# A change to a kernel

A Trainium2 kernel in raw Bass. Each change is traced through the code before it is run; then its result is given, and at the end why.

## The inputs

From the reference program:

~~~python
kernel_name = 'mk_metaformer_d2_conv_nchw128_r4_430bcb'
~~~

The reference program's inputs, by name, type and shape:

~~~text
x: float32 [8, 32, 16, 16]
L0_conv_freq_weights: float32 [32]
L0_conv_wq: float32 [32, 32]
L0_conv_bq: float32 [32]
L0_conv_wk: float32 [32, 32]
L0_conv_bk: float32 [32]
L0_conv_wv: float32 [32, 32]
L0_conv_bv: float32 [32]
L0_conv_wo: float32 [32, 32]
L0_conv_bo: float32 [32]
L0_ffn_ffn_w1: float32 [33, 19, 32, 128]
L0_ffn_ffn_b1: float32 [33, 19, 128]
L0_ffn_ffn_w2: float32 [33, 19, 128, 32]
L0_ffn_ffn_b2: float32 [33, 19, 32]
L0_ffn_wq: float32 [33, 19, 32, 32]
L0_ffn_wk: float32 [33, 19, 32, 32]
L0_ffn_wv: float32 [33, 19, 32, 32]
L0_ffn_wo: float32 [33, 19, 32, 32]
L0_ffn_attn_mask: bool [33, 19]
L0_ffn_ffn_mask: bool [33, 19]
L1_conv_w_off: float32 [54, 32, 3, 3]
L1_conv_b_off: float32 [54]
L1_conv_w: float32 [32, 32, 3, 3]
L1_conv_b: float32 [32]
L1_conv_gamma: float32 [32]
L1_conv_beta: float32 [32]
L1_ffn_gate_w: float32 [16, 32]
L1_ffn_gate_b: float32 [16]
L1_ffn_weight1: float32 [16, 33, 128]
L1_ffn_weight2: float32 [16, 129, 32]
~~~

## The kernel

This version passes the check below. Parts that the changes do not touch are left out, as marked.

~~~python
import concourse.bass as bass
from concourse import mybir
from contextlib import ExitStack
import numpy as np
B, C, H, W = 8, 32, 16, 16
N = H * W
P = 128
BP = P // C
J = B // BP
F = J * N
NH = N // P
STEPS, OPS = 33, 19
HID = 128
DG, K = 2, 3
TAPS = K * K
CG = C // DG
GK = DG * TAPS
# ... lines 18 to 26 stand in the diff
WINBANK = (5, 1)
WROWS = 8
SROWS = 4
NSTART = H + 1
MID = (SROWS - 1) / 2
SBLK = 2 * W
KBG = TAPS * BP * DG
# ... lines 34 to 41 stand in the diff
XROWS = SROWS + H + 4
K3 = 3
f32 = mybir.dt.float32
i32 = mybir.dt.int32
u32 = mybir.dt.uint32
ALU = mybir.AluOpType
ACT = mybir.ActivationFunctionType
AX = mybir.AxisListType
def constants():
# ... lines 51 to 53 left out
    cols["center"] = np.eye(P) - cols["mean"]
# ... lines 55 to 78 left out
def step_codes():
    return np.broadcast_to(4 * np.arange(STEPS)[None, :] - NONE, (OPS, STEPS)).astype(np.float32)
class Chain:
    def __init__(self, eng, sem):
        self.eng, self.sem, self.n = eng, sem, 0
# ... lines 84 to 87 left out
def metaformer_kernel(nc, a, out):
# ... lines 89 to 91 left out
    def sb(name, shape, dt=f32):
        return ctx.enter_context(nc.sbuf_tensor(name, shape, dt))
    sems = {}
    def sem(name):
        if name not in sems:
            sems[name] = ctx.enter_context(nc.semaphore(name))
        return sems[name]
    with ctx:
        cst = sb("cst", [P, NCST])
        NFIRST = CA["eps"][1]
        def const(name):
            return cst[:, CA[name][0]:CA[name][1]]
        ident, meanm, center, fold, ones, repl = (
            const(n) for n in ("ident", "mean", "center", "fold", "ones", "repl"))
        zero = cst[:, CA["base"][1] - 1:CA["base"][1]]
# ... lines 107 to 112 stand in the diff
        a4s = sb("a4s", [P, 4, C])
        a4t = sb("a4t", [P, 4, P])
        r4 = sb("r4", [P, 4, P])
        acol = sb("acol", [P, 4])
        bvrow = sb("bvrow", [P, C])
        q_sb = sb("q_sb", [P, F])
        k_sb = sb("k_sb", [P, F])
        v_sb = sb("v_sb", [P, J * NH, P])
        negmax = sb("negmax", [P, B, NH])
        att = sb("att", [P, F])
        masks = sb("masks", [OPS, 2, STEPS], i32)
        codes = sb("codes", [OPS, STEPS])
        table = sb("table", [OPS, 2, STEPS + TPAD])
        nexts_op = sb("nexts_op", [OPS, STEPS + 1], i32)
        nexts = sb("nexts", [1, OPS * (STEPS + 1)], i32)
        top = sb("top", [1, 8])
        topi = sb("topi", [1, 8], u32)
        rs4 = sb("rs4", [P, 4, C])
        w1 = sb("w1", [P, 2, HID])
        w2b1 = sb("w2b1", [HID, 2, C + 1])
        b2 = sb("b2", [P, 2])
# ... lines 134 to 142 left out
        xwin = sb("xwin", [P, J, XROWS, W])
# ... lines 144 to 158 left out
        probs = smatT[:, :, :, :, :].rearrange("p r k g n -> p (r k g n)")[:, 0:4 * F].rearrange(
            "p (r h m) -> p r h m", r=4, h=NH)
        probsT = early[:, 0:B * F].rearrange("p (r h m) -> p r h m", r=B, h=NH)
        relu = smatT[:, :, :, :, :].rearrange("p r k g n -> p (r k g n)")[:, 0:BP * F].rearrange(
# ... lines 163 to 166 left out
        bn = sb("bn", [P, 9])
# ... lines 168 to 179 left out
        rest = sb("rest", [P, N])
        pm = sb("pm", [P, N])
        pmT = sb("pmT", [P, NH, P])
        ut = sb("ut", [P, J * NH, P])
        pooled = sb("pooled", [P, E, BP, J])
        stacked = sb("stacked", [P, E // BP, BP, B])
        hid = sb("hid", [HID, E * B])
        eo = sb("eo", [P, BP, C])
        eoT = sb("eoT", [P, C])
# ... lines 189 to 195 stand in the diff
        for n in ATT:
            sem("r_" + n)
        loop_sems = range(sem(LOOP[0]).num, sem("r_" + ATT[-1]).num + 1)
        assert len(loop_sems) == len(LOOP) + len(ATT)
        for n in ("l_pick", "go_pe", "go_act", "go_sp", "clear_pe", "clear_act"):
            sem(n)
        load_sems = []
        for p in range(2):
            first = sem("l_w1_%d" % p).num
            sem("l_w2_%d" % p)
            sem("l_b2_%d" % p)
            load_sems.append(range(first, sem("l_attn_w_%d" % p).num + 1))
            assert len(load_sems[p]) == 4
        block = ctx.enter_context(nc.Block())
        def dr(name):
            return a[name]
        def every_pair(ap):
            return ap.unsqueeze(0).broadcast_to([BP, *ap.shape])
# ... lines 214 to 216 left out
        def att_pe(pe, px, weights, u_half=None, clock=None):
            S = lambda n: sem(px + n)
            wq_, wk_, wv_, wo_ = weights
            def project(bank, w, j):
                nc.tensor.matmul(ps[:, bank, 0:N], w, u[:, j * N:(j + 1) * N], start=True, stop=True).then_inc(S("proj"), 1)
            def scores(ts):
                for h in range(NH):
                    for t in ts:
                        j, bp = t // BP, t % BP
                        rows, q0 = slice(C * bp, C * bp + C), j * N + h * P
# ... lines 227 to 270 left out
            else:
                for bank, w in ((0, wq_), (2, wk_)):
                    nc.tensor.matmul(ps[:, bank, :], w, u[:, :], start=True, stop=True).then_inc(S("proj"), 1)
# ... lines 274 to 311 left out
        def att_act(act, px, bk):
# ... lines 313 to 330 left out
            def reciprocals(j):
                half = slice(j * N, j * N + N)
                act.wait_ge(S("su"), j + 1)
                total = ps[:, 4, 0:N] if j and px == "a_" else ps[:, 2, half]
                nc.scalar.activation(rstd[:, half], total, ACT.Ln).then_inc(S("ln"), 1)
                act.wait_ge(S("ln"), j + 1)
                nc.scalar.activation(rstd[:, half], rstd[:, half], ACT.Exp, scale=-1.0).then_inc(S("re"), 1)
# ... lines 338 to 348 left out
        def table_step(link, t):
            am, fm_ = masks[:, 0, :], masks[:, 1, :]
            t0, t1 = table[:, 0, :], table[:, 1, :]
            if t == 0:
                link.eng.wait_ge(sem("ld_m"), 48)
                link(nc.vector.memset(table[:, :, STEPS:], 0.0))
                link(nc.vector.tensor_tensor(t1[:, 0:STEPS], am, fm_, ALU.max))
                link(nc.vector.scalar_tensor_tensor(out=t0[:, 0:STEPS], in0=am, scalar=2.0, in1=codes[:, :],
                                                    op0=ALU.mult, op1=ALU.add))
            elif t == 1:
                link(nc.vector.tensor_tensor(t0[:, 0:STEPS], t0[:, 0:STEPS], fm_, ALU.add))
                link(nc.vector.tensor_tensor(t0[:, 0:STEPS], t0[:, 0:STEPS], t1[:, 0:STEPS], ALU.mult))
            elif t < 5:
                for n in (2 * (t - 2), 2 * (t - 2) + 1):
                    d, (src_, dst) = 1 << n, ((t0, t1) if n % 2 == 0 else (t1, t0))
                    link(nc.vector.tensor_tensor(dst[:, 0:STEPS], src_[:, 0:STEPS], src_[:, d:d + STEPS], ALU.min))
            elif t == 5:
                nc.vector.tensor_scalar(nexts_op[:, :], t0[:, 0:STEPS + 1], float(NONE), None,
                                        ALU.add).then_inc(sem("table_op"), 1)
        def att_dve(dve, px, bq, bv, between=None):
            S = lambda n: sem(px + n)
            def queries(j, count):
                half = slice(j * N, j * N + N)
                dve.wait_ge(S("proj"), count)
                nc.vector.tensor_scalar(q_sb[:, half], ps[:, 0, 0:N] if halves else ps[:, 0, half], bq, QSCALE,
                                        ALU.add, ALU.mult).then_inc(S("q"), 1)
# ... lines 375 to 382 left out
            def attended(j):
                half = slice(j * N, j * N + N)
                dve.wait_ge(S("av"), j + 1)
                dve.wait_ge(S("re"), j + 1)
                nc.vector.tensor_tensor(att[:, half], ps[:, 3 if j else 7, 0:N], rstd[:, half],
                                        ALU.mult).then_inc(S("att"), 1)
            halves = px == "a_"
            queries(0, 1)
            if between:
                between()
# ... lines 393 to 400 left out
            else:
                nc.vector.tensor_tensor(v_sb[:, :, :].rearrange("p i (g c) -> p (i g) c", c=C),
                                        ps[:, 7, :].rearrange("p (i c) -> p i c", c=C),
                                        bv.unsqueeze(1).broadcast_to([P, J * NH * BP, C]),
                                        ALU.add).then_inc(S("v"), 1)
# ... lines 406 to 411 left out
            attended(0)
            attended(1)
        def keep_clock(n, bank, weights=meanm, data=cst[:, 0:N]):
            for _ in range(n):
                nc.tensor.matmul(ps[:, bank, 0:N], weights, data, start=True, stop=True)
        def keep_long(n, bank):
            for _ in range(n):
                nc.tensor.matmul(ps[:, bank, :], meanm, cst[:, 0:2 * N], start=True, stop=True)
# ... lines 420 to 431 stand in the diff
                nc.tensor.matmul(ps[:, VBANK[j], 0:N], meanm, sq[:, j * N:(j + 1) * N],
                                 start=True, stop=True).then_inc(sem("norm_var"), 1)
            keep_clock(fills, bank)
        def norm_act(act, i, eps, shift=0.0):
            for j in range(J):
                act.wait_ge(sem("norm_c"), J * (i - 1) + j + 1)
                nc.scalar.activation(sq[:, j * N:(j + 1) * N], ps[:, CBANK[j], 0:N], ACT.Square, bias=shift).then_inc(sem("norm_sq"), 1)
            for j in range(J):
                half = slice(j * N, j * N + N)
                act.wait_ge(sem("norm_var"), J * (i - 1) + j + 1)
                nc.scalar.activation(rstd[:, half], ps[:, VBANK[j], 0:N], ACT.Ln, bias=eps).then_inc(sem("norm_ln"), 1)
                act.wait_ge(sem("norm_ln"), J * (i - 1) + j + 1)
                nc.scalar.activation(rstd[:, half], rstd[:, half], ACT.Exp, scale=-0.5).then_inc(sem("norm_rstd"), 1)
        def norm_dve(dve, i, j):
            dve.wait_ge(sem("norm_rstd"), J * (i - 1) + j + 1)
            return ps[:, CBANK[j], 0:N], rstd[:, j * N:(j + 1) * N]
        def recurrent(eng, body):
            cur = eng.alloc_register("cur")
            op = eng.alloc_register("op")
# ... lines 451 to 460 stand in the diff
                eng.reg_add(at, at, cur)
                ati = eng.snap(at, min_val=0, max_val=OPS * (STEPS + 1) - 1)
                eng.load(code, nexts[0:1, bass.ds(ati, 1)])
                eng.reg_alu(cur, code, 2, ALU.logical_shift_right)
# ... lines 465 to 504 stand in the diff
                    sem("l_w1_%d" % p), 16)
# ... lines 506 to 522 stand in the diff
                pe.sem_clear(sem("clear_pe"))
            def attention(self, pe, wi, p):
# ... lines 525 to 532 stand in the diff
                for g in range(BP):
                    rows = slice(C * g, C * g + C)
                    nc.tensor.matmul(ps[:, g, :], w1[rows, p, :], u[rows, :],
                                     start=True, stop=True).then_inc(sem("l_hid"), 1)
                pe.wait_ge(sem("l_w2_%d" % p), 16)
                pe.wait_ge(sem("l_b2_%d" % p), 16)
                pe.wait_ge(sem("l_rc"), 1)
                nc.tensor.matmul(ps[0:1, 5, 0:C], rcol[:, :], w2, start=True, stop=False)
                nc.tensor.matmul(ps[0:1, 5, 0:C], b2[0:C, p:p + 1], ident[0:C, 0:C],
                                 start=False, stop=True).then_inc(sem("l_col"), 1)
                for g in range(BP):
                    pe.wait_ge(sem("l_relu_dve" if g % 2 else "l_relu_act"), g // 2 + 1)
                    last = nc.tensor.matmul(ps[C * g:C * g + C, 4, :], w2, relu[:, g, :],
# ... lines 546 to 570 stand in the diff
                for g in (0, 2):
                    act.wait_ge(sem("l_hid"), g + 1)
# ... lines 573 to 590 stand in the diff
                for g in range(BP):
                    rows = slice(C * g, C * g + C)
                    last = nc.vector.tensor_copy(r4[rows, :, rows], rs4[rows, :, :])
                last.then_inc(sem("r_w"), 1)
                att_dve(dve, "r_", zero, None)
# ... lines 596 to 602 stand in the diff
                    nc.vector.tensor_scalar(relu[:, g, :], ps[:, g, :], w2b1[:, p, C:C + 1], 0.0,
                                            ALU.add, ALU.max).then_inc(sem("l_relu_dve"), 1)
# ... lines 605 to 641 stand in the diff
            link(nc.vector.max_index(topi[:, :], top[:, :], ps[0:1, 5, 0:OPS]))
            dve.sem_inc(sem("go_sp"), 1)
            dve.sem_inc(sem("go_pe"), 1)
            dve.sem_inc(sem("go_act"), 1)
        def by_fit(eng, fit_run, wide_run):
            eng.wait_ge(sem("c_fit"), 1)
            fits = eng.alloc_register("fits")
            eng.load(fits, fiti[0:1, 0:1])
            with eng.If_cmp(fits, 0, "IS_NE"):
                fit_run(eng)
            with eng.If_cmp(fits, 0, "IS_EQ"):
# ... lines 653 to 687 left out
        def relu_later(act, jh):
            act.wait_ge(sem("p_ax"), jh)
            nc.scalar.activation(tx[:, jh, :, :], tx[:, jh, :, :], ACT.Relu, bias=1.0, scale=-1.0).then_inc(sem("p_tx"), 1)
        def sigmoid_mask(dve, link, jh):
            dve.wait_ge(sem("c_me"), jh + 1)
            m = msk[:, jh, :]
            link(nc.vector.tensor_scalar(m, m, 1.0, None, ALU.add))
            link(nc.vector.reciprocal(m, m))
        def row_weights(dve, jh):
# ... lines 697 to 700 left out
            nc.vector.scalar_tensor_tensor(out=ty[:, jh, :, :], in0=disty[:, jh, :, :], scalar=-1.0 if jh else 1.0,
                                           in1=msk[:, jh, :].unsqueeze(2).broadcast_to([P, KBG, SROWS]),
                                           op0=ALU.mult, op1=ALU.mult).then_inc(sem("s_ty"), 1)
        def tent_y(act):
# ... lines 705 to 708 left out
            nc.scalar.activation(d, d, ACT.Relu, bias=1.0, scale=-1.0).then_inc(sem("s_ay"), 1)
# ... lines 710 to 712 left out
        def relu_x(act):
            act.wait_ge(sem("s_ax"), 1)
            nc.scalar.activation(tx[:, 0, :, :], distx[:, :, :], ACT.Relu, bias=1.0, scale=-1.0).then_inc(sem("s_tx"), 1)
        def window_transposes(jh, bank, part=range(12)):
            j, t0 = jh // NH, -SROWS if jh % NH == 0 else 5
            for i in part:
                t = t0 + i
                n = 2 * SROWS if t + SROWS < NSTART else SROWS
                rows = xwin[:, j, SROWS + t:SROWS + t + n, :].rearrange("p r c -> p (r c)")
                last = nc.tensor.transpose(ps[0:n * W, bank + i // 4, (i % 4) * P:(i % 4 + 1) * P], rows, ident)
            return last
        def keep_windows(copy, jh, bank, done):
            got = ps[:, bank:bank + 3, :].rearrange("p b (s x) -> p (b s) x", x=P)
            for g in range(DG):
                rows, chans = slice(64 * g, 64 * g + 64), slice(CG * g, CG * g + CG)
# ... lines 728 to 736 left out
        def step_weights(n, part=slice(0, K3)):
            jh, ki = n // K, n % K
            count = part.stop - part.start
            us = slice(BP * DG * (K * ki + part.start), BP * DG * (K * ki + part.stop))
            shape = [P, count * BP * DG, SROWS, W]
            return nc.vector.tensor_tensor(
                smat[:, n % 3, BP * part.start:BP * part.stop, :].rearrange("p u (g r c) -> p (u g) r c", g=DG, c=W),
                ty[:, jh, us, :].unsqueeze(3).broadcast_to(shape), tx[:, jh, us, :].unsqueeze(2).broadcast_to(shape),
                ALU.mult)
# ... lines 746 to 765 left out
        def fit_act(act):
# ... lines 767 to 772 left out
            for n in range(NSTEP):
# ... lines 774 to 777 left out
                bank = 3 * (n % 2)
                nc.scalar.activation(smatT[:, n % 2, :, :, :].rearrange("p k g n -> p (k g n)"),
                                     ps[:, bank:bank + 3, :].rearrange("p b n -> p (b n)"),
# ... lines 781 to 790 left out
        def fit_pe(pe):
            def transposes(n):
                bank = 3 * (n % 2)
# ... lines 794 to 797 left out
                for u in range(K * BP):
                    if n == 0 and u % BP == 0:
                        pe.wait_ge(sem("f_w0"), u // BP + 1)
                    last = nc.tensor.transpose(ps[:, bank + u // BP, (u % BP) * P:(u % BP + 1) * P],
                                               smat[:, n % 3, u, :], ident)
                last.then_inc(sem("f_tr"), 1)
            def products(n):
# ... lines 805 to 809 left out
                for blk in range(P // SBLK):
                    cols = slice(blk * SBLK, (blk + 1) * SBLK)
# ... lines 812 to 826 left out
            keep_clock(2, 0)
# ... lines 828 to 837 left out
        def wide_dve(dve):
# ... lines 839 to 845 left out
            for jh in range(J * NH):
                o = om[:, jh, 0, :].rearrange("p (k b g) -> p k b g", b=BP, g=DG)
                link(nc.vector.tensor_tensor(
                    o, o, const("widen").rearrange("p (k g) -> p k g", g=DG).unsqueeze(2).broadcast_to([P, TAPS, BP, DG]),
                    ALU.add))
# ... lines 851 to 855 left out
            for n, (jh, ki, g, w_) in enumerate(WIDE):
                if n % WJH == 0:
                    if jh:
                        sigmoid_mask(dve, link, jh)
                    for w in range(2):
# ... lines 861 to 866 left out
                        link(nc.vector.tensor_tensor(tyw[:, w, jh, :, :], distw[:, w, :, :],
                                                     msk[:, jh, :].unsqueeze(2).broadcast_to(shape), ALU.mult))
# ... lines 869 to 872 left out
                us = slice(K * BP * ki, K * BP * (ki + 1))
# ... lines 874 to 876 left out
                nc.vector.tensor_tensor(smat[:, n % 3, :, :].rearrange("p u (r c) -> p u r c", c=W),
                                        rows.unsqueeze(3).broadcast_to(shape), colw.unsqueeze(2).broadcast_to(shape),
                                        ALU.mult).then_inc(sem("w_w"), 1)
# ... lines 880 to 882 left out
        def wide_act(act):
# ... lines 884 to 893 left out
            for n, (jh, ki, g, w_) in enumerate(WIDE):
                if n % WJH == 0:
                    for w in range(2):
# ... lines 897 to 900 left out
                        nc.scalar.activation(d, d, ACT.Relu, bias=1.0, scale=-1.0).then_inc(sem("w_ay"), 1)
# ... lines 902 to 907 left out
        def wide_pe(pe):
            pe.wait_ge(sem("f_xta"), DG * (J * NH - 1))
            for j in range(J):
                for w in range(2):
                    last = nc.tensor.transpose(
                        ps[:, 2 + j, w * P:(w + 1) * P],
                        xwin[:, j, XTOP + WROWS * w:XTOP + WROWS * w + WROWS, :].rearrange("p r c -> p (r c)"), ident)
# ... lines 915 to 949 left out
        def _(sp):
            for j in range(J):
                sp.dma_start(x[:, j * N:(j + 1) * N], dr("x")[:, j * N:(j + 1) * N]).then_inc(sem("ld_x%d" % j), 16)
            sp.dma_start(a4[:, :, :], every_pair(dr("L0_conv_w4"))).then_inc(sem("ld_a"), 16)
            sp.dma_start(acol[:, :], every_pair(dr("L0_conv_col"))).then_inc(sem("ld_a"), 16)
            sp.dma_start(bvrow[:, :], dr("L0_conv_bv").partition_broadcast(P)).then_inc(sem("ld_a"), 16)
            sp.dma_start(masks[:, 0, :], dr("L0_ffn_attn_mask")).then_inc(sem("ld_m"), 16)
            sp.dma_start(masks[:, 1, :], dr("L0_ffn_ffn_mask")).then_inc(sem("ld_m"), 16)
            sp.dma_start(codes[:, :], dr("codes")).then_inc(sem("ld_m"), 16)
            sp.wait_ge(sem("table_op"), 1)
            sp.dma_start(nexts[0:1, :].rearrange("a (o s) -> a o s", o=OPS), nexts_op[:, :]).then_inc(sem("table"), 16)
            sp.wait_ge(sem("table"), 16)
            recurrent(sp, SPBody())
            for j in range(J):
                half = slice(j * N, j * N + N)
                sp.wait_ge(sem("out_ready"), j + 1)
                sp.dma_start(out[:, half], fin[:, half]).then_inc(sem("stored"), 16)
            sp.wait_ge(sem("stored"), 16 * J)
        @block.gpsimd
        def _(pool):
# ... lines 970 to 974 left out
            pool.dma_start(woff_n[:, :], dr("L1_conv_w_off").rearrange("o c a b -> o (c a b)")).then_inc(sem("ld_c"), 16)
            pool.dma_start(wc_n[:, :], dr("L1_conv_w").rearrange("o c a b -> o (c a b)")).then_inc(sem("ld_c"), 16)
            pool.dma_start(gw_n[:, :], dr("L1_ffn_gate_w")).then_inc(sem("ld_c"), 16)
            pool.dma_start(boff[:, :], dr("L1_conv_b_off").partition_broadcast(P)).then_inc(sem("ld_c"), 16)
            pool.dma_start(ccol[:, :], every_pair(dr("L1_conv_col"))).then_inc(sem("ld_d"), 16)
            pool.dma_start(gb[:, :], dr("L1_ffn_gate_b").rearrange("(e k) -> e k", k=1).unsqueeze(1).broadcast_to(
                [E, B, 1])).then_inc(sem("ld_d"), 16)
            w1_ = dr("L1_ffn_weight1").rearrange("(q g) d h -> g d q h", g=BP)
            for g in range(BP):
                pool.dma_start(ew1[C * g:C * g + C, :, :], w1_[g, 0:C, :, :]).then_inc(sem("ld_d"), 16)
            pool.dma_start(eb1[:, :], dr("L1_ffn_weight1")[:, C, :]).then_inc(sem("ld_d"), 16)
            w2_ = dr("L1_ffn_weight2").rearrange("e h o -> h e o")
            pool.dma_start(ew2[:, :, :], w2_[0:HID, :, :]).then_inc(sem("ld_d"), 16)
            pool.dma_start(eb2[:, :], dr("L1_ffn_weight2")[:, HID, :]).then_inc(sem("ld_d"), 16)
            pool.wait_ge(sem("b_u"), 3)
            nc.gpsimd.memset(xwin[:, :, 0:XTOP, :], 0.0).then_inc(sem("zero_x"), 1)
            nc.gpsimd.memset(xwin[:, :, XTOP + H:, :], 0.0).then_inc(sem("zero_x"), 1)
            nc.gpsimd.memset(xt[:, :, :, :, :], 0.0).then_inc(sem("zero_x"), 1)
            for g in range(DG):
                other = slice(CG * (1 - g), CG * (1 - g) + CG)
                nc.gpsimd.memset(xtw[:, :, g, :, :, other], 0.0).then_inc(sem("zero_x"), 1)
            tents_pool(pool)
        @block.scalar
        def _(act):
            act.dma_start(cst[:, 0:NFIRST], dr("cst")[:, 0:NFIRST]).then_inc(sem("ld_norm"), 16)
            act.dma_start(cst[:, NFIRST:], dr("cst")[:, NFIRST:]).then_inc(sem("ld_cst"), 16)
# ... lines 1001 to 1008 left out
            for g in range(BP):
                rows = slice(C * g, C * g + C)
# ... lines 1011 to 1020 left out
            def exp_mask(jh):
                act.wait_ge(sem("c_oms"), jh + 1)
                nc.scalar.activation(msk[:, jh, :], om[:, jh, 2, :], ACT.Exp, scale=-1.0).then_inc(sem("c_me"), 1)
# ... lines 1024 to 1040 left out
            link(nc.scalar.activation(bn[:, 2:3], ps[:, 1, 0:1], ACT.Ln, bias=eps5))
            nc.scalar.activation(bn[:, 3:4], bn[:, 2:3], ACT.Exp, scale=-0.5).then_inc(sem("c_rs"), 1)
            act.wait_ge(sem("c_stat"), 4)
            norm_act(act, 4, eps5, bn[:, 8:9])
# ... lines 1045 to 1052 left out
        def _(pe):
            pe.wait_ge(sem("warm"), 1)
            keep_clock(3, 5, sq[:, 0:P], sq[:, 0:N])
            pe.wait_ge(sem("ld_norm"), 16)
            norm_pe(pe, 1, lambda j: (sem("ld_x%d" % j), 16), 2)
# ... lines 1058 to 1062 left out
                    nc.tensor.transpose(ps[0:C, 2, tap * OCH:(tap + 1) * OCH].rearrange("c (t k g) -> c t g k", t=3, g=DG),
                                        woff_n[:, tap::TAPS], ident[0:OCH, 0:OCH])
                for tap in range(TAPS):
                    nc.tensor.transpose(ps[0:C, 3, tap * C:(tap + 1) * C], wc_n[:, tap::TAPS], ident[0:C, 0:C])
                nc.tensor.transpose(ps[0:C, 4, 0:E], gw_n[:, :], ident[0:E, 0:E]).then_inc(sem("c_w"), 1)
            att_pe(pe, "a_", [a4t[:, n, :] for n in range(4)], "a_u", keep_clock)
            norm_pe(pe, 2, lambda j: (sem("a_x"), j + 1), 2)
            pe.wait_ge(sem("b_u"), 1)
            nc.tensor.matmul(ps[0:1, 5, 0:C], u[0:C, 0:1], ident[0:C, 0:C], start=True, stop=True).then_inc(sem("b_col"), 1)
# ... lines 1072 to 1080 stand in the diff
                ki, kj = tap // K, tap % K
                to, frm, n = max(0, 1 - kj), max(0, kj - 1), W - abs(kj - 1)
                for bp in range(BP):
                    rows = slice(C * bp, C * bp + C)
                    for j in range(J):
                        o = ps[OPAD * j:OPAD * j + OPAD, bp, 0:N].rearrange("o (r c) -> o r c", c=W)
                        last = nc.tensor.matmul(o[:, :, to:to + n], woff[rows, tap, :],
                                                xwin[rows, j, XTOP - 1 + ki:XTOP - 1 + ki + H, frm:frm + n],
# ... lines 1089 to 1106 left out
            keep_clock(2, 4)
            pe.wait_ge(sem("f_xtd"), DG)
            window_transposes(3, WINBANK[1]).then_inc(sem("c_xt"), 1)
            keep_clock(4, 4)
            def to_end():
                keep_clock(4, 4)
# ... lines 1113 to 1115 left out
                nc.tensor.matmul(ps[:, 1, 0:1], fold, bn[:, 1:2], start=True, stop=True).then_inc(sem("c_fold"), 1)
                keep_clock(5, 4)
                def shift():
                    pe.wait_ge(sem("c_stat"), 3)
                    nc.tensor.matmul(ps[:, 5, 0:1], center, bn[:, 7:8], start=True, stop=True).then_inc(sem("c_fold"), 1)
                norm_pe(pe, 4, lambda j: (sem("c_xn"), j + 1), 2, 4, shift)
# ... lines 1122 to 1138 left out
                keep_clock(2, 4)
# ... lines 1140 to 1143 left out
                keep_clock(1, 4)
# ... lines 1145 to 1151 left out
                keep_clock(1, 1)
# ... lines 1153 to 1167 left out
                keep_clock(1, 1)
# ... lines 1169 to 1180 left out
        def _(dve):
            nc.vector.memset(sq[:, 0:N], 0.0).then_inc(sem("warm"), 1)
            link = Chain(dve, sem("d_main"))
            def weights_of_1():
# ... lines 1185 to 1188 left out
                for g in range(BP):
                    rows = slice(C * g, C * g + C)
# ... lines 1191 to 1193 left out
            for j in range(J):
                centered, scale = norm_dve(dve, 1, j)
                nc.vector.scalar_tensor_tensor(out=u[:, j * N:(j + 1) * N], in0=centered, scalar=acol[:, 0:1], in1=scale,
                                               op0=ALU.mult, op1=ALU.mult).then_inc(sem("a_u"), 1)
# ... lines 1198 to 1202 left out
            for j in range(J):
                half = slice(j * N, j * N + N)
                dve.wait_ge(sem("a_wo"), j + 1)
                nc.vector.scalar_tensor_tensor(out=x[:, half], in0=ps[:, j, 0:N], scalar=acol[:, 3:4], in1=x[:, half],
                                               op0=ALU.add, op1=ALU.add).then_inc(sem("a_x"), 1)
            centered, scale = norm_dve(dve, 2, 0)
            for cols in (FIRST, REST):
                nc.vector.tensor_tensor(u[:, cols], centered[:, cols], scale[:, cols], ALU.mult).then_inc(sem("b_u"), 1)
            dve.wait_ge(sem("b_col"), 1)
# ... lines 1212 to 1219 stand in the diff
                for j in range(J):
                    last = nc.vector.tensor_copy(gwt[C * g:C * g + C, j, :, g, j], ps[0:C, 4, 0:E])
            last.then_inc(sem("c_wd"), 1)
            nc.vector.tensor_copy(ebcol[:, :].rearrange("p (e b) -> p e b", b=B),
# ... lines 1224 to 1230 stand in the diff
            for bp in (1, 3):
                dve.wait_ge(sem("c_omc"), bp + 1)
                nc.vector.tensor_copy(omc[:, bp, :], ps[:, bp, 0:N]).then_inc(sem("c_omd"), 1)
            def offsets(jh):
                j, h = jh // NH, jh % NH
                dve.wait_ge(sem("c_om"), h + 1)
                got = ps[:, OMBANK[h], :].rearrange("p (b j o) -> p b j o", b=BP, j=J)[:, :, j, :]
                nc.vector.tensor_tensor(om[:, jh, :, :].rearrange("p t (k b g) -> p b (t k) g", b=BP, g=DG),
                                        got[:, :, 0:OCH].rearrange("p b (x g) -> p b x g", g=DG),
                                        offb[:, :].rearrange("p (x g) -> p x g", g=DG).unsqueeze(1).broadcast_to(
                                            [P, BP, OCH // DG, DG]),
                                        ALU.add).then_inc(sem("c_oms"), 1)
# ... lines 1243 to 1257 left out
            first_weights(slice(0, 1))
# ... lines 1259 to 1261 left out
            first_weights(slice(1, 2))
            first_weights(slice(2, K3))
# ... lines 1264 to 1266 left out
            link(nc.vector.bn_stats(stats[:, :], ps[:, 7, :]))
            nc.vector.bn_aggr(agg[:, :], stats[:, :]).then_inc(sem("c_stat"), 1)
            dve.wait_ge(sem("c_fold"), 1)
            link(nc.vector.tensor_tensor(bn[:, 0:1], agg[:, 0:1], ps[:, 0, 0:1], ALU.subtract))
            nc.vector.scalar_tensor_tensor(out=bn[:, 1:2], in0=bn[:, 0:1], scalar=bn[:, 0:1], in1=agg[:, 1:2],
                                           op0=ALU.mult, op1=ALU.add).then_inc(sem("c_stat"), 1)
            link(nc.vector.tensor_tensor(bn[:, 5:6], ps[:, 0, 0:1], ccol[:, 0:1], ALU.add))
            link(nc.vector.tensor_tensor(bn[:, 6:7], ccol[:, 0:1], bn[:, 5:6], ALU.subtract))
            dve.wait_ge(sem("c_rs"), 1)
# ... lines 1276 to 1282 stand in the diff
                                           op0=ALU.mult, op1=ALU.add).then_inc(sem("c_stat"), 1)
            scaled(1)
            dve.wait_ge(sem("c_fold"), 3)
            nc.vector.tensor_copy(bn[:, 8:9], ps[:, 5, 0:1]).then_inc(sem("c_stat"), 1)
            dve.wait_ge(sem("c_stat"), 4)
            for j in range(J):
                centered, scale = norm_dve(dve, 4, j)
                nc.vector.scalar_tensor_tensor(out=u[:, j * N:(j + 1) * N], in0=centered, scalar=bn[:, 8:9], in1=scale,
                                               op0=ALU.add, op1=ALU.mult).then_inc(sem("e_u"), 1)
            dve.wait_ge(sem("e_lg"), 1)
            link(nc.vector.max(ltop[:, :], ps[:, 0, 0:N]))
            link(nc.vector.tensor_scalar(lnm[:, 0:1], ltop[:, 0:1], gb[:, 0:1], -1.0, ALU.add, ALU.mult))
            nc.vector.tensor_tensor(lnm[:, 1:2], lnm[:, 0:1], gb[:, 0:1], ALU.add).then_inc(sem("e_max"), 1)
# ... lines 1296 to 1299 left out
            nc.vector.scalar_tensor_tensor(out=pm[:, :], in0=pr[:, :], scalar=lnm[:, 3:4], in1=mask[:, :],
                                           op0=ALU.mult, op1=ALU.mult).then_inc(sem("e_pm"), 1)
# ... lines 1302 to 1305 left out
            for j in range(J):
                last = nc.vector.tensor_tensor(pooled[:, :, :, j], both[:, j, :, :, j],
                                               const("ownc").unsqueeze(1).broadcast_to([P, E, BP]), ALU.mult)
            last.then_inc(sem("e_in"), 1)
            dve.wait_ge(sem("e_sel"), 3)
            nc.vector.tensor_tensor(stacked[:, :, :, :].rearrange("p q g b -> p q g b"),
                                    ps[:, 5, 0:E * B].rearrange("p (q g b) -> p q g b", g=BP, b=B),
                                    const("ownc").unsqueeze(1).unsqueeze(3).broadcast_to([P, E // BP, BP, B]),
                                    ALU.mult).then_inc(sem("e_in"), 1)
            dve.wait_ge(sem("e_mlp"), 2)
            link(nc.vector.tensor_tensor(eo[:, :, :], ps[:, 7, 0:BP * C].rearrange("p (g o) -> p g o", g=BP),
                                         const("owne").unsqueeze(2).broadcast_to([P, BP, C]), ALU.mult))
            link(nc.vector.tensor_reduce(eoT[:, :], eo[:, :, :].rearrange("p g o -> p o g"), AX.X, ALU.add))
            for j in range(J):
                nc.vector.tensor_tensor(eol[:, j, :, :], eoT[:, :].unsqueeze(1).broadcast_to([P, BP, C]),
                                        const("own")[:, j * BP:(j + 1) * BP].unsqueeze(2).broadcast_to([P, BP, C]),
                                        ALU.mult).then_inc(sem("e_ol"), 1)
            for j in range(J):
                half = slice(j * N, j * N + N)
                dve.wait_ge(sem("e_y"), j + 1)
                nc.vector.scalar_tensor_tensor(out=fin[:, half], in0=ps[:, 2 + j, 0:N], scalar=bn[:, 7:8], in1=x[:, half],
                                               op0=ALU.add, op1=ALU.add).then_inc(sem("out_ready"), 1)
def pair_major(v):
    return np.asarray(v).reshape(BP, J, C, N).transpose(0, 2, 1, 3).reshape(P, F)
def kernel(**inputs):
# ... lines 1331 to 1341 left out
    inputs["L0_ffn_w4"] = np.concatenate([inputs.pop("L0_ffn_" + n) for n in ("wq", "wk", "wv", "wo")], -1)
    b1 = np.asarray(inputs.pop("L0_ffn_ffn_b1"))
    inputs["L0_ffn_ffn_w2b1"] = np.concatenate([inputs.pop("L0_ffn_ffn_w2"), b1[..., None]], -1)
    for name, v in inputs.items():
# ... lines 1346 to 1348 left out
        elif name in ("L0_ffn_w4", "L0_ffn_ffn_w1", "L0_ffn_ffn_w2b1", "L0_ffn_ffn_b2"):
# ... lines 1350 to 1352 left out
    out = nc.dram_tensor("out", (P, F), f32, kind="ExternalOutput").ap()
    metaformer_kernel(nc, aps, out)
    res = _run(nc, [arrays], core_ids=[0]).results[0]["out"]
    return np.ascontiguousarray(res.reshape(BP, C, J, H, W).transpose(0, 2, 1, 3, 4)).reshape(B, C, H, W)
~~~

## The check

Each version is built for the chip and then run in the instruction-level simulator with its race detector on. The run must end, and the outputs must be finite and agree with the reference within bounds. A version can fail by a data race, a semaphore race, a deadlock, NaN or inf, wrong values, a read of memory that it has not written, or a refusal by the build. The simulator fills memory that was never written with NaN and refuses most reads of bytes that still belong to an earlier tile.

## Change 1, to the kernel above

~~~diff
--- before.py
+++ after.py
@@ -18,9 +18,9 @@
 OCH = 3 * GK
 E, TOPK = 16, 8
 QSCALE = float(C) ** -0.5
-NEST = (3, 3, 2)
-assert 2 * NEST[0] * NEST[1] * NEST[2] >= STEPS
-NONE = 4 * STEPS
+ROUNDS = (STEPS + 1) // 2
+NONE = 256
+assert NONE >= 4 * STEPS
 TPAD = 32
 TAKEN = -3e38
 OMBANK = (4, 0)
@@ -34,8 +34,7 @@
 ACT_COPIES = (1, 2, 6)
 CBANK, VBANK = (6, 7), (0, 1)
 FIRST, REST = slice(0, 1), slice(1, N)
-FILL = (0, 1)
-LONG = 3
+LONG = 1
 OPAD = 64
 CENTER = TAPS // 2
 XTOP = SROWS + 2
@@ -107,6 +106,7 @@
         eps6, eps5 = cst[:, CA["eps"][0]:CA["eps"][0] + 1], cst[:, CA["eps"][0] + 1:CA["eps"][1]]
         x = sb("x", [P, F])
         u = sb("u", [P, F])
+        xs = sb("xs", [P, F])
         sq = sb("sq", [P, F])
         rstd = sb("rstd", [P, F])
         a4 = sb("a4", [P, 4, C])
@@ -189,7 +189,7 @@
         eol = sb("eol", [P, J, BP, C])
         fin = sb("fin", [P, F])
         ps = ctx.enter_context(nc.psum_tensor("ps", [P, 8, 512], f32))
-        LOOP = ["l_col", "l_done", "l_hc", "l_rc", "l_hid", "l_relu_act", "l_relu_dve", "l_ffn", "l_h"]
+        LOOP = ["l_col", "l_done", "l_hc", "l_rc", "l_hid", "l_relu_act", "l_relu_dve", "l_ffn", "l_h", "l_xs"]
         ATT = ["w", "proj", "q", "k", "v", "sc", "mx", "ex", "pt", "pta", "ptd", "su", "ln", "re", "av", "att", "wo", "fin"]
         for n in LOOP:
             sem(n)
@@ -420,12 +420,12 @@
         def keep_warm(n, bank):
             for _ in range(n):
                 nc.tensor.matmul(ps[0:C, bank, 0:2 * C], meanm[:, 0:C], cst[:, 0:2 * C], start=True, stop=True)
-        def norm_pe(pe, i, ready, fills, bank=5, between=None):
+        def norm_pe(pe, i, ready, fills, bank=5, between=None, src=x):
             for j in range(J):
                 if j and between:
                     between()
                 pe.wait_ge(*ready(j))
-                nc.tensor.matmul(ps[:, CBANK[j], 0:N], center, x[:, j * N:(j + 1) * N],
+                nc.tensor.matmul(ps[:, CBANK[j], 0:N], center, src[:, j * N:(j + 1) * N],
                                  start=True, stop=True).then_inc(sem("norm_c"), 1)
             for j in range(J):
                 pe.wait_ge(sem("norm_sq"), J * (i - 1) + j + 1)
@@ -451,10 +451,10 @@
             code = eng.alloc_register("code")
             at = eng.alloc_register("at")
             wi = eng.alloc_register("wi")
-            live = eng.alloc_register("live")
+            stride = eng.alloc_register("stride")
             has_att = eng.alloc_register("has_att")
             has_ffn = eng.alloc_register("has_ffn")
-            def fetch():
+            def fetch(p):
                 body.start(eng)
                 eng.load(op, topi[0:1, 0:1])
                 eng.reg_mul(at, op, STEPS + 1)
@@ -465,40 +465,33 @@
                 if body.loads:
                     eng.reg_mul(wi, cur, OPS)
                     eng.reg_add(wi, wi, op)
+                    eng.reg_alu(wi, wi, STEPS * OPS - 1, ALU.min)
+                    body.load(eng, wi, p)
                 eng.reg_add(cur, cur, 1)
             eng.reg_mov(cur, 0)
-            eng.reg_mov(live, 1)
-            fetch()
-            with eng.Fori(0, NEST[0]), eng.If_cmp(live, 1, "IS_EQ"), \
-                    eng.Fori(0, NEST[1]), eng.If_cmp(live, 1, "IS_EQ"), eng.Fori(0, NEST[2]):
+            eng.reg_mov(stride, 1)
+            fetch(0)
+            with eng.Fori(0, ROUNDS, stride):
                 for p in range(2):
-                    with eng.If_cmp(live, 1, "IS_EQ"):
-                        with eng.If_cmp(code, NONE, "IS_LT"):
-                            body.begin(eng)
-                            eng.reg_alu(has_ffn, code, 1, ALU.bitwise_and)
-                            eng.reg_alu(has_att, code, 2, ALU.bitwise_and)
-                            with eng.If_cmp(has_att, 0, "IS_NE"):
-                                body.attention(eng, wi, p)
-                            with eng.If_cmp(has_ffn, 0, "IS_NE"):
-                                body.ffn(eng, wi, p, fetch)
-                            with eng.If_cmp(has_ffn, 0, "IS_EQ"):
-                                body.no_ffn(eng, p, fetch)
-                        with eng.If_cmp(code, NONE, "IS_GE"):
-                            body.finish(eng)
-                            eng.reg_mov(live, 0)
+                    with eng.If_cmp(code, NONE, "IS_LT"):
+                        body.begin(eng, p)
+                        eng.reg_alu(has_ffn, code, 1, ALU.bitwise_and)
+                        eng.reg_alu(has_att, code, 2, ALU.bitwise_and)
+                        with eng.If_cmp(has_att, 0, "IS_NE"):
+                            body.attention(eng, wi, p)
+                        with eng.If_cmp(has_ffn, 0, "IS_NE"):
+                            body.ffn(eng, p, fetch)
+                        with eng.If_cmp(has_ffn, 0, "IS_EQ"):
+                            body.no_ffn(eng, p, fetch)
+                eng.reg_alu(stride, code, 8, ALU.logical_shift_right)
+                eng.reg_mul(stride, stride, ROUNDS)
+                eng.reg_add(stride, stride, 1)
         class SPBody:
             loads = True
             def start(self, sp):
                 sp.wait_ge(sem("go_sp"), 1)
                 sp.sem_clear(sem("go_sp"))
-            def begin(self, sp):
-                pass
-            def attention(self, sp, wi, p):
-                i = sp.snap(wi, min_val=0, max_val=STEPS * OPS - 1)
-                w4 = dr("L0_ffn_w4")[bass.ds(i, 1), :, :].rearrange("o c d -> (o c) d")
-                sp.dma_start(rs4[:, :, :].rearrange("p a c -> p (a c)"), every_pair(w4)).then_inc(
-                    sem("l_attn_w_%d" % p), 16)
-            def ffn(self, sp, wi, p, fetch):
+            def load(self, sp, wi, p):
                 i = sp.snap(wi, min_val=0, max_val=STEPS * OPS - 1)
                 step = lambda name: dr("L0_ffn_ffn_" + name)[bass.ds(i, 1)]
                 sp.dma_start(w1[:, p, :], every_pair(step("w1").rearrange("o c d -> (o c) d"))).then_inc(
@@ -506,17 +499,23 @@
                 sp.dma_start(w2b1[:, p, :], step("w2b1").rearrange("o c d -> (o c) d")).then_inc(sem("l_w2_%d" % p), 16)
                 sp.dma_start(b2[:, p:p + 1], every_pair(step("b2").rearrange("o (c k) -> (o c) k", k=1))).then_inc(
                     sem("l_b2_%d" % p), 16)
-                fetch()
+            def begin(self, sp, p):
+                pass
+            def attention(self, sp, wi, p):
+                i = sp.snap(wi, min_val=0, max_val=STEPS * OPS - 1)
+                w4 = dr("L0_ffn_w4")[bass.ds(i, 1), :, :].rearrange("o c d -> (o c) d")
+                sp.dma_start(rs4[:, :, :].rearrange("p a c -> p (a c)"), every_pair(w4)).then_inc(
+                    sem("l_attn_w_%d" % p), 16)
+            def ffn(self, sp, p, fetch):
+                fetch(1 - p)
             def no_ffn(self, sp, p, fetch):
-                fetch()
-            def finish(self, sp):
-                pass
+                fetch(1 - p)
         class PEBody:
             loads = False
             def start(self, pe):
                 pe.wait_ge(sem("go_pe"), 1)
                 pe.sem_clear(sem("go_pe"))
-            def begin(self, pe):
+            def begin(self, pe, p):
                 pe.wait_ge(sem("c_wa"), 2 * BP)
                 pe.wait_ge(sem("c_wd"), 1)
                 pe.wait_ge(sem("clear_pe"), 1)
@@ -525,8 +524,7 @@
                 pe.wait_ge(sem("r_w"), 1)
                 att_pe(pe, "r_", [r4[:, n, :] for n in range(4)])
                 pe.wait_ge(sem("r_fin"), 1)
-            def ffn(self, pe, wi, p, fetch):
-                keep_clock(FILL[p], 7)
+            def ffn(self, pe, p, fetch):
                 w2 = w2b1[:, p, 0:C]
                 pe.wait_ge(sem("l_w1_%d" % p), 16)
                 nc.tensor.matmul(ps[:, 6, 0:1], w1[0:C, p, :], u[0:C, 0:1], start=True, stop=True).then_inc(sem("l_hc"), 1)
@@ -546,25 +544,22 @@
                                             start=True, stop=True)
                 last.then_inc(sem("l_ffn"), 1)
                 keep_long(LONG, 7)
-                fetch()
+                fetch(1 - p)
             def no_ffn(self, pe, p, fetch):
                 nc.tensor.matmul(ps[0:1, 5, 0:C], u[0:C, 0:1], ident[0:C, 0:C],
                                  start=True, stop=True).then_inc(sem("l_col"), 1)
-                fetch()
-            def finish(self, pe):
-                norm_pe(pe, 3, lambda j: (sem("b_x"), j + 1), 0)
-                keep_long(LONG + 1, 5)
+                fetch(1 - p)
         class ACTBody:
             loads = False
             def start(self, act):
                 act.wait_ge(sem("go_act"), 1)
                 act.sem_clear(sem("go_act"))
-            def begin(self, act):
+            def begin(self, act, p):
                 act.wait_ge(sem("clear_act"), 1)
                 act.sem_clear(sem("clear_act"))
             def attention(self, act, wi, p):
                 att_act(act, "r_", 0.0)
-            def ffn(self, act, wi, p, fetch):
+            def ffn(self, act, p, fetch):
                 act.wait_ge(sem("l_w2_%d" % p), 16)
                 act.wait_ge(sem("l_hc"), 1)
                 nc.scalar.activation(rcol[:, :], ps[:, 6, 0:1], ACT.Relu, bias=w2b1[:, p, C:C + 1]).then_inc(sem("l_rc"), 1)
@@ -573,18 +568,19 @@
                     nc.scalar.activation(relu[:, g, :], ps[:, g, :], ACT.Relu,
                                          bias=w2b1[:, p, C:C + 1]).then_inc(sem("l_relu_act"), 1)
                 act.sem_inc(sem("l_done"), 1)
-                fetch()
+                fetch(1 - p)
             def no_ffn(self, act, p, fetch):
                 act.sem_inc(sem("l_done"), 1)
-                fetch()
-            def finish(self, act):
-                pass
+                fetch(1 - p)
         class DVEBody:
             loads = False
             def start(self, dve):
                 pass
-            def begin(self, dve):
-                pass
+            def begin(self, dve, p):
+                dve.sem_clear(loop_sems)
+                dve.sem_clear(load_sems[1 - p])
+                dve.sem_inc(sem("clear_pe"), 1)
+                dve.sem_inc(sem("clear_act"), 1)
             def attention(self, dve, wi, p):
                 dve.wait_ge(sem("l_attn_w_%d" % p), 16)
                 dve.wait_ge(sem("zero_r4"), 1)
@@ -596,7 +592,7 @@
                 dve.wait_ge(sem("r_wo"), J)
                 nc.vector.tensor_copy(u[:, :].rearrange("p (j n) -> p j n", j=J), ps[:, 0:J, 0:N]).then_inc(sem("r_fin"), 1)
                 dve.wait_ge(sem("r_fin"), 1)
-            def ffn(self, dve, wi, p, fetch):
+            def ffn(self, dve, p, fetch):
                 dve.wait_ge(sem("l_w2_%d" % p), 16)
                 def hidden(g):
                     dve.wait_ge(sem("l_hid"), g + 1)
@@ -605,37 +601,31 @@
                 hidden(1)
                 self.pick(dve)
                 hidden(3)
-                fetch()
+                fetch(1 - p)
                 dve.wait_ge(sem("l_b2_%d" % p), 16)
                 dve.wait_ge(sem("l_ffn"), 1)
+                for j in range(J):
+                    half = slice(j * N, j * N + N)
+                    nc.vector.scalar_tensor_tensor(out=xs[:, half], in0=ps[:, 4, half], scalar=b2[:, p:p + 1],
+                                                   in1=x[:, half], op0=ALU.add, op1=ALU.add).then_inc(sem("l_xs"), 1)
                 nc.vector.tensor_scalar(u[:, :], ps[:, 4, :], b2[:, p:p + 1], None, ALU.add).then_inc(sem("l_h"), 1)
                 dve.wait_ge(sem("l_h"), 1)
-                self.end(dve, p)
+                dve.wait_ge(sem("l_done"), 1)
             def no_ffn(self, dve, p, fetch):
                 self.pick(dve)
-                fetch()
-                self.end(dve, p)
+                fetch(1 - p)
+                summed()
+                for name in ("w1", "w2", "b2"):
+                    dve.wait_ge(sem("l_%s_%d" % (name, p)), 16)
+                dve.wait_ge(sem("l_done"), 1)
             def pick(self, dve):
                 dve.wait_ge(sem("l_col"), 1)
                 pick_op(dve, "l_pick")
                 dve.sem_clear(sem("l_pick"))
-            def end(self, dve, p):
-                dve.wait_ge(sem("l_done"), 1)
-                dve.sem_clear(loop_sems)
-                dve.sem_clear(load_sems[p])
-                dve.sem_inc(sem("clear_pe"), 1)
-                dve.sem_inc(sem("clear_act"), 1)
-            def finish(self, dve):
-                for j in range(J):
-                    half = slice(j * N, j * N + N)
-                    nc.vector.tensor_tensor(x[:, half], x[:, half], u[:, half], ALU.add).then_inc(sem("b_x"), 1)
-                dve.wait_ge(sem("zero_x"), 5)
-                for j in range(J):
-                    centered, scale = norm_dve(dve, 3, j)
-                    nc.vector.scalar_tensor_tensor(out=xwin[:, j, XTOP:XTOP + H, :],
-                                                   in0=centered.rearrange("p (r c) -> p r c", r=H), scalar=0.0,
-                                                   in1=scale.rearrange("p (r c) -> p r c", r=H),
-                                                   op0=ALU.max, op1=ALU.mult).then_inc(sem("c_u"), 1)
+        def summed():
+            for j in range(J):
+                half = slice(j * N, j * N + N)
+                nc.vector.tensor_tensor(xs[:, half], x[:, half], u[:, half], ALU.add).then_inc(sem("l_xs"), 1)
         def pick_op(dve, name):
             link = Chain(dve, sem(name))
             link(nc.vector.max(top[:, :], ps[0:1, 5, 0:OPS]))
@@ -1072,9 +1062,11 @@
             weights_of_3()
             pe.wait_ge(sem("b_u"), 3)
             pe.wait_ge(sem("table"), 16)
-            keep_warm(18, 7)
-            keep_long(LONG, 7)
+            keep_warm(14, 7)
+            keep_long(3, 7)
             recurrent(pe, PEBody())
+            norm_pe(pe, 3, lambda j: (sem("l_xs"), j + 1), 0, src=xs)
+            keep_long(2, 5)
             pe.wait_ge(sem("c_wd"), 1)
             pe.wait_ge(sem("c_u"), J)
             for tap in (CENTER, *range(CENTER), *range(CENTER + 1, TAPS)):
@@ -1212,8 +1204,6 @@
             pick_op(dve, "d_pick")
             centered, scale = norm_dve(dve, 2, 1)
             nc.vector.tensor_tensor(u[:, N:], centered, scale, ALU.mult).then_inc(sem("b_u"), 1)
-            dve.sem_inc(sem("clear_pe"), 1)
-            dve.sem_inc(sem("clear_act"), 1)
             dve.wait_ge(sem("zero_c"), 3)
             dve.wait_ge(sem("c_w"), 1)
             for g in range(BP):
@@ -1224,7 +1214,16 @@
                                   ident[0:E, 0:E].unsqueeze(2).broadcast_to([E, E, B])).then_inc(sem("c_wd"), 1)
             dve.wait_ge(sem("ld_c"), 64)
             dve.wait_ge(sem("table"), 16)
+            dve.wait_ge(sem("b_u"), 3)
+            summed()
             recurrent(dve, DVEBody())
+            dve.wait_ge(sem("zero_x"), 5)
+            for j in range(J):
+                centered, scale = norm_dve(dve, 3, j)
+                nc.vector.scalar_tensor_tensor(out=xwin[:, j, XTOP:XTOP + H, :],
+                                               in0=centered.rearrange("p (r c) -> p r c", r=H), scalar=0.0,
+                                               in1=scale.rearrange("p (r c) -> p r c", r=H),
+                                               op0=ALU.max, op1=ALU.mult).then_inc(sem("c_u"), 1)
             link(nc.vector.tensor_tensor(offb[:, :].rearrange("p (t k g) -> p t k g", t=3, g=DG),
                                          boff[:, :].rearrange("p (t g k) -> p t k g", t=3, g=DG),
                                          const("base").rearrange("p (t k g) -> p t k g", t=3, g=DG), ALU.add))
@@ -1276,7 +1275,7 @@
             link(nc.vector.tensor_tensor(bn[:, 4:5], bn[:, 3:4], ccol[:, 1:2], ALU.mult))
             def scaled(j):
                 half = slice(j * N, j * N + N)
-                nc.vector.scalar_tensor_tensor(out=x[:, half], in0=ps[:, 7, half], scalar=bn[:, 4:5], in1=x[:, half],
+                nc.vector.scalar_tensor_tensor(out=x[:, half], in0=ps[:, 7, half], scalar=bn[:, 4:5], in1=xs[:, half],
                                                op0=ALU.mult, op1=ALU.add).then_inc(sem("c_xn"), 1)
             scaled(0)
             nc.vector.scalar_tensor_tensor(out=bn[:, 7:8], in0=bn[:, 6:7], scalar=bn[:, 4:5], in1=ccol[:, 2:3],
~~~

### Trace

1. Hunks in order.
 - Constants: `ROUNDS` = 17, `NONE` = 256, `LONG` = 1, `FILL` gone.
 - New SBUF buffer `xs` [P, 512].
 - `l_xs` joins `LOOP`, hence `loop_sems`.
 - `norm_pe` gains `src`.
 - `recurrent`: `live` and the nested loops give way to one `Fori` with register `stride`; `fetch(p)` also loads weights of parity p.
 - SP body: w1, w2b1, b2 loads move into `load`.
 - PE and ACT bodies: `finish` gone.
 - DVE body: clears move from `end` to `begin`; `xs` is written per step; `summed()` is new.
 - PE stream: filler counts change; norm 3 comes after the loop, from `xs`.
 - DVE stream: initial clear increments go; `summed()` precedes the loop; norm 3 follows it; `scaled` reads `xs`.

2. Codes. An active entry is 4s + 2a + f - 256 and an inactive one is 0, so after `+NONE` the values are at most 131, or 256 for none. Shifting by 8 gives 0 or 1. Stride is therefore 1 or 18, and 18 ends a 17-trip loop from any index. A NONE fetched in p=0 skips p=1; one fetched in p=1 ends the round. With 34 half rounds for 33 steps the count suffices. Before the last fetch `cur` is at most 33, so `at` is at most 18*34+33 = 645, the declared bound.

3. After NONE, `cur` is 64 and `wi` would be at least 1216. `eng.reg_alu(wi, wi, STEPS * OPS - 1, ALU.min)` caps it at 626. The unused load is in bounds and fills an unread buffer.

4. Does the prefetch overwrite weights in use? In step p, SP waits `go_sp`, which DVE raises in `pick`, then loads parity 1-p. Its old readers belong to the previous step: PE reads end at `l_ffn`, ACT's relu reads are joined through `l_relu_act`, and DVE's b2 reads precede `l_h`, which DVE awaits. No overlap there.

5. Do load clears meet increments? `begin(p)` does `dve.sem_clear(load_sems[1 - p])`, and parity 1-p DMAs start only after `go_sp` later in that step. The previous step waited for all its loads: in `ffn` through PE's w1 wait plus w2 and b2; in `no_ffn` through `for name in ("w1", "w2", "b2")`; attention through `l_attn_w`. At the first trip parity 0 is loaded and only parity 1 is cleared. Ordered.

6. Can `go_act` or `go_sp` be raised twice before its clear? A `no_ffn` step has attention, which needs ACT's exponentials and SP's `l_attn_w`. An `ffn` step's `l_col` needs ACT's `l_rc`, and DVE waits for SP's w2. Each engine must have finished the earlier fetch, so one increment cannot be lost.

7. PE needs `clear_pe` per step; `begin` supplies one at each step, including the first, replacing the removed pre-loop pair. No deadlock from that.

8. New buffer `xs`: `summed()` writes all 512 columns before the loop, after `dve.wait_ge(sem("b_u"), 3)`, so `u` is complete. Inside `ffn`, `ps[:, 4, half]` is one PSUM input beside SBUF `x`, legal. A final `scaled` reads `xs` after the loop. The space total cannot be formed; growth is 2 KiB per partition.

9. Banks after the loop: norm 3 writes 6 and 7. Bank 6's hidden column was read by ACT before `l_rc`; bank 7's attention product was read before PE's output stage. `keep_long(2, 5)` follows the picker's reads, since PE passed `go_pe`. Banks 0 and 1 had their readers joined by `l_ffn` or `r_fin`. DVE may still read bank 4 in its last `u` add, but those writes avoid bank 4.

10. Now `l_xs`. Increments: two per `summed()` or `ffn`. Waits: only PE, after the loop, for 1 and 2. Clears: `dve.sem_clear(loop_sems)` in `begin`. Does DVE know its increments landed before it clears? In `ffn`, the two `xs` instructions are followed by the `u` one, and `dve.wait_ge(sem("l_h"), 1)` waits for the last on a strict FIFO engine. That side closes.

11. Before the loop: `summed()` issues two [128,256] adds; then `recurrent` does register work and loads in `fetch(0)`, and `begin` clears. No printed line waits for `l_xs` or for a later vector instruction. The PSUM page of the Trainium skill says sequencer-only instructions wait only for earlier engine instructions to be dispatched, not completed. A semaphore clear is such an instruction. It may therefore run with the adds in flight, leaving 1 or 2 in `l_xs` after it. Whether a register load holds the queue the skill does not say.

12. The same in `no_ffn`: `summed()` comes after `fetch(1 - p)`, then waits on the three loads and `l_done`. The loads came a step earlier and ACT raises `l_done` independently of the adds. Those waits can all pass with the adds unfinished, and the next `begin` clears `l_xs`. Unlike `l_h` in the other branch, nothing waits for the adds.

13. Consequence: with a late increment left over, the post-loop `pe.wait_ge` on `l_xs` can be met by the pre-loop or a `no_ffn` step's increment rather than the last step's, and PE reads `xs` before its final write. In the old code `b_x` was raised outside any cleared range, so this hazard is new.

14. Register-valued `stride` changing inside its own `Fori` depends on the builder; the printed lines do not settle it. Norm 3's DVE write of `xwin` keeps `dve.wait_ge(sem("zero_x"), 5)`.

15. Weighing: data, banks, prefetch buffers and loop exit are ordered. The open fault is `l_xs`: increments and their clear on DVE have no wait between them, before the first step and after every step without an FFN. The pre-loop instance occurs whenever a step runs, so it is met first. A semaphore race is the likely outcome; a pass remains possible if the clear is treated as in order with the vector instructions.

Verdict before the run: it fails with a semaphore race (chance of passing: 40 in 100).

### Result

The version failed with a semaphore race.

~~~text
SemaphoreRace: DVE (I-3436) clears semaphore 109:l_xs from 2 to 0 but is not ordered after these increments of it, which may then land after it:
  DVE (I-3413) (incremented it to 1)
  DVE (I-3414) (incremented it to 2)
~~~

## Trying a fix

Step 11 found this fault: I-3413 and I-3414 are likely the two pre-loop adds of `summed()`, and I-3436 the first clear of 109:`l_xs`. A wait for both in `begin` also covers step 12, as every later clear passes there.

~~~diff
--- before.py
+++ after.py
@@ -578,4 +578,5 @@
                 pass
             def begin(self, dve, p):
+                dve.wait_ge(sem("l_xs"), J)
                 dve.sem_clear(loop_sems)
                 dve.sem_clear(load_sems[1 - p])
~~~

Exactly J = 2 increments precede every `begin`: two from the first `summed()`, then two per step on either branch. The wait therefore counts both before the clear and cannot starve. PE passes `go_pe` after the last clear, so its later waits see only the last step's counts. The failure likely came at the first step, so the register `stride` in `Fori`, the prefetch and the loop exit are still untried; these are the remaining risks. Chance of passing: 80 in 100.

The patched version failed with a semaphore race.

~~~text
SemaphoreRace: The program ends on core 0 but no engine of the core is ordered after these semaphore increments. Wait for each on core 0 before the program ends (a plain Pool drain also waits for Pool's own DMAs):
  semaphore $134 l_w1_0: SP (I-236) (incremented it to 16)
  semaphore $136 l_b2_0: SP (I-246) (incremented it to 16)
~~~

### A second try, on top of the first

The `l_xs` clear is no longer reported, and the run reaches the end, where a fault hidden by the first shows. SP's I-236 and I-246 raise `l_w1_0` (134) and `l_b2_0` (136) to 16, and nothing is ordered after them. `fetch` calls `body.load` for every code. A fetched NONE still starts three DMAs for a step that never runs, so the waits in `ffn` or `no_ffn` are never reached; step 3 saw that load but only as an address question. Why `l_w2_0` is not named cannot be settled here. A repair can wait for that load or not issue it. Its parity depends on the number of active steps, so guarding the load by `code` is simpler, keeps the prefetch for every real step and covers all three semaphores.

~~~diff
--- before.py
+++ after.py
@@ -467,5 +467,6 @@
                     eng.reg_add(wi, wi, op)
                     eng.reg_alu(wi, wi, STEPS * OPS - 1, ALU.min)
-                    body.load(eng, wi, p)
+                    with eng.If_cmp(code, NONE, "IS_LT"):
+                        body.load(eng, wi, p)
                 eng.reg_add(cur, cur, 1)
             eng.reg_mov(cur, 0)
~~~

Each load now belongs to a step that runs: `ffn` waits for its three semaphores through PE, ACT and DVE, and `no_ffn` waits for them on DVE. No active step loses a load, since the same `code` admits the step, so no wait starves. `wi` is still computed outside the guard. The remaining risks are the extra branch inside `fetch` with its `snap`, and wrong values, which neither message excludes; both weigh little. Chance of passing: 83 in 100.

The patched version passed the check.

The run confirms both repairs in the simulator; the patched version was not run on a chip. Together they cure both faults. The `l_xs` wait adds order only after `no_ffn` and before the first step, since `ffn` already waits for `l_h`. The guard keeps the prefetch for each step that runs and gives up only the unused load. `ALU.min` then protects no access: a running step has `wi` at most 626.

## Why change 1 failed

For `l_xs` the deciding rule comes from the message and agrees with the Trainium skill's PSUM page: a clear from the sequencer is not ordered after engine instructions that it has only dispatched. The older kernel signalled with `b_x`, which no clear covered. By that page a chip could be harmed too (not run).

The second rule comes from the second message: each DMA's increment needs some engine ordered after it before the program ends. The change broke this by moving the weight loads from SP's `ffn` into `fetch`. Before, a load started only inside a step whose code was below `NONE` and had its FFN bit set, and that step's own FFN waits consumed it. Afterwards the load ran one step ahead, whatever the code, while the waits stayed inside steps that run.

The trace in hindsight. The forecast was right about the failure. Step 11 decided it, and step 12 found the same gap after `no_ffn`. Those steps hold.

If the pair is the pre-loop one, the result also answers for the checker, though not for the chip, what step 11 left open: the checker does not count the register loads as ordering. It also removes the doubt in step 15 that the clear might be taken as in order with vector instructions.

The trace missed the second fault. Step 3 saw the load after NONE and tested only its bounds and its buffer, and step 5 followed only loads that a later step waits for. Step 15 therefore named `l_xs` as the open fault when two were there. Step 14's doubt about `stride` is closed only for the build and simulator, by the patched version passing with the same loop.

To carry over. When a change adds a semaphore to a range that is cleared, check on each path to the clear, including the path into the first trip, that the clear is ordered after every increment. A wait for the full count gives that order, and so, for an increment by an engine instruction, does a wait for a later engine instruction (not a sequencer-only one) of the same in-order engine; the clearing engine makes the wait, or an engine that it waits for in turn. When a change prefetches, find the wait for the last prefetch too, whose step may never run.
